# A change to a kernel

A Trainium2 kernel in raw Bass for eight cores. Each change is traced through the code before it is run; then its result is given, and at the end why.

## The inputs

From the reference program:

~~~python
kernel_name = 'mk_prb_d2_jaxref_r8_466ff4'
~~~

The reference program's inputs, by name, type and shape, before any split over the cores:

~~~text
L0_attn_u: float32 [2, 1024, 256]
L0_attn_W_in: float32 [256, 1288]
L0_attn_conv_w: float32 [768, 4]
L0_attn_conv_b: float32 [768]
L0_attn_dt_bias: float32 [8]
L0_attn_A_log: float32 [8]
L0_attn_D_param: float32 [8]
L0_attn_norm_w: float32 [512]
L0_attn_W_out: float32 [512, 256]
L0_ffn_w_gate_up: float32 [2048, 256]
L0_ffn_w_proj: float32 [256, 1024]
L1_attn_W_qkv: float32 [768, 256]
L1_attn_b_qkv: float32 [768]
L1_attn_W_out: float32 [256, 256]
L1_attn_b_out: float32 [256]
L1_ffn_weight: float32 [256, 256]
L1_ffn_bias: float32 [256]
L1_ffn_ln_gamma: float32 [256]
L1_ffn_ln_beta: float32 [256]
~~~

## The kernel

This version passes the check below. Parts that the changes do not touch are left out, as marked.

~~~python
from contextlib import ExitStack
import concourse.bass as bass
from concourse import mybir
F32 = mybir.dt.float32
BF16 = mybir.dt.bfloat16
F16 = mybir.dt.float16
ALU = mybir.AluOpType
ACT = mybir.ActivationFunctionType
AX = mybir.AxisListType
P = 128
B, L, D = 2, 1024, 256
NCORES = 8
KD = D // P
SPAN = 512
SPANS = L // SPAN
TT = SPAN // P
NT = L // P
DI, DS, NH, HD, TAPS = 512, 128, 8, 64, 4
CONV = DI + 2 * DS
NXC, NZ = CONV // P, DI // P
FH = 1024
NJ = FH // P
GROUP = 64
AH, AD = 16, 16
HG = 4
# ... lines 26 to 32 stand in the diff
SHARE = NCORES // B
QN = L // SHARE
QS = QN // SPANS
QB = P // SHARE
UNIT_TILES = [[[0], [1, 3], [2]], [[0], [1], [2], [3], [4], [5, 7], [6]]]
# ... lines 38 to 43 stand in the diff
def maximum_steps():
    def look(part, gr):
        return [("look", part, HG * gr + h) for h in range(HG)]
# ... lines 47 to 65 left out
        steps.extend(step for at, step in due if at == n)
# ... lines 67 to 96 left out
QK_COLS = [2 * QS, SPAN, SPAN]
# ... lines 98 to 119 left out
LAST_TILES = [range(0, 2), range(2, 3), range(3, TT)]
# ... lines 121 to 130 left out
def build(nc, u, W_in, conv_w, conv_b, dt_bias, A_log, D_param, norm_w, W_out0, w_gate_up, w_proj,
          W_qkv, b_qk, b_v, W_out1, b_out1, w_ffn, b_ffn, gamma, beta, own, unseen1, unseen2, out):
    with ExitStack() as ctx:
        def sb(name, shape, dt=F32):
# ... lines 135 to 141 stand in the diff
        wqkvT = sb("wqkvT", [P, KD, 3 * D])
        wo1T = sb("wo1T", [P, GROUPS, D])
        wfT = sb("wfT", [P, KD, D], BF16)
        identf = sb("identf", [P, P])
        identb = sb("identb", [P, P], BF16)
        upper = sb("upper", [P, P])
# ... lines 148 to 150 left out
        sums_of = sb("sums_of", [P, P])
# ... lines 152 to 166 stand in the diff
        gam = sb("gam", [P, KD])
        bet = sb("bet", [P, KD])
        x = sb("x", [P, NT, D])
        xn = sb("xn", [P, TT, D])
        xnT = sb("xnT", [P, KD, SPAN])
# ... lines 172 to 186 left out
        kst = [m.bitcast(BF16).rearrange("p (h t) -> p h t", h=AH) for m in (arena_a[:, 3072:7168], arena_b[:, 0:4096])]
# ... lines 188 to 193 left out
        xs = xs_mem[:, :].rearrange("p (i t) -> p i t", i=NXC)
# ... lines 195 to 204 left out
        h32 = sb("h32", [P, 3, SPAN])
        hsq = sb("hsq", [P, 2, SPAN])
        hacc = sb("hacc", [P, SPAN])
        btok, gm = arena_d[:, 0:128], arena_d[:, 128:256]
        xw, sdec = arena_d[:, 768:1280], arena_d[:, 1280:1792]
        state = arena_d[:, 1792:2816].rearrange("p (m e) -> p m e", m=2)
# ... lines 211 to 214 left out
        qst = [m.bitcast(BF16).rearrange("p (h q) -> p h q", h=AH) for m in (
            h32[:, 0:2, :].rearrange("p a b -> p (a b)"), arena_d[:, 0:1024])]
        yacc = sb("yacc", [P, SPAN])
        junk = [m.bitcast(BF16) for m in (hacc[:, :], h32[:, 2, :])]
        mx = sb("mx", [P, 3, AH])
# ... lines 220 to 226 stand in the diff
        veps = sb("veps", [P, NT])
        rstd = sb("rstd", [P, NT])
# ... lines 229 to 233 left out
        bank_g = ctx.enter_context(nc.psum_tensor("bank_g", [P, 512], F32))
# ... lines 235 to 242 stand in the diff
    sem = g.sem
# ... lines 244 to 261 left out
    ld_gu, ld_win, ld_conv, ld_small, ld_ffn = (
        [sem(f"ld_gu{i}") for i in range(pieces)], sem("ld_win"), sem("ld_conv"), sem("ld_small"), sem("ld_ffn"))
# ... lines 264 to 268 left out
    cleared, made, aexp_ready, nega_ready = sem("cleared"), sem("made"), sem("aexp_ready"), sem("nega_ready")
    first_stat, first_var, first_rstd, first_xn = sem("first_stat"), sem("first_var"), sem("first_rstd"), sem("first_xn")
    wo0_scaled, bo_joined, bv_wide, bv_full, bo_ready = (
# ... lines 272 to 285 stand in the diff
            sp.dma_start(dst, src).then_inc(ld_conv, 16)
        sp.dma_start(stage[2].rearrange("p (j d) -> p j d", d=D), g.w_proj.rearrange("(j p) d -> p j d", p=P)).then_inc(ld_gu[2], 16)
        sp.dma_start(st_f, g.w_ffn.rearrange("(k p) o -> p k o", p=P)).then_inc(ld_ffn, 16)
        for dst, src in (
            (g.wo0[:, :, :], g.W_out0.rearrange("(i p) n -> p i n", p=P)),
            (g.wqkvT[:, :, :], g.W_qkv.rearrange("(k p) n -> p k n", p=P)),
            (g.wo1T[:, :, :].rearrange("p g n -> p (g n)"), g.W_out1),
            (g.sel[:, :], g.own),
            (g.mask1[:, :], g.unseen1),
# ... lines 295 to 303 left out
        ):
            sp.dma_start(dst, src).then_inc(ld_small, 16)
    def small_loaded(engine):
        engine.wait_ge(ld_small, 16 * small_loads)
    def constants(pool):
# ... lines 309 to 315 stand in the diff
        pool.memset(ones, 1.0).then_inc(cleared, 1)
        pool.memset(g.raw[0][:, :, 0:3], 0.0).then_inc(cleared, 1)
        pool.wait_ge(cleared, cleared_count)
        for block, (base, step) in enumerate(((GROUP - 1, -1), (-GROUP, 1))):
            cols = slice(GROUP * block, GROUP * (block + 1))
            pool.affine_select(out=g.pairs[:, cols], in_=g.pairs[:, cols], compare_op=ALU.is_ge, fill=0.0, base=base,
                               pattern=[[0, GROUP]], channel_multiplier=step).then_inc(made, 1)
        pool.affine_select(out=g.identf[:, :], in_=g.identf[:, :], compare_op=ALU.not_equal, fill=1.0, base=0,
                           pattern=[[-1, P]], channel_multiplier=1).then_inc(made, 1)
        pool.affine_select(out=g.upper[:, :], in_=g.upper[:, :], compare_op=ALU.is_ge, fill=0.0, base=0,
                           pattern=[[1, P]], channel_multiplier=-1).then_inc(made, 1)
# ... lines 327 to 333 stand in the diff
        engine.wait_ge(made, made_count)
# ... lines 335 to 412 left out
        nc.vector.tensor_reduce(fsum, st_f, AX.XY, ALU.add, apply_absolute_value=True).then_inc(fsum_ready, 1)
# ... lines 414 to 441 left out
    cols = slice(TT * s, TT * (s + 1))
# ... lines 443 to 449 left out
def one_sequence(nc, m):
    g = type("Mem", (), m)
    sem = g.sem
    x_loaded, x_out = [sem("x_loaded0"), sem("x_loaded1")], sem("x_out")
    setup = setup_weights(nc, g)
    ln_stat, ln_var, ln_rstd, xn_ready = sem("ln_stat"), sem("ln_var"), sem("ln_rstd"), sem("xn_ready")
# ... lines 456 to 462 stand in the diff
        sem("conv_first"), sem("conv_tap"), sem("xs_ready"), sem("halo_ready"))
    decay_rel, decay_ready, edec_ready, wend_diff, wend_exp = (
        sem("decay_rel"), sem("decay_ready"), sem("edec_ready"), sem("wend_diff"), sem("wend_exp"))
    cdec_ready, over_chunk = sem("cdec_ready"), sem("over_chunk")
    x_turned, bg_ready, s_full, y_full = sem("x_turned"), sem("bg_ready"), sem("s_full"), sem("y_full")
    xdt_ready, bg_read, xw_ready, m_ready = (
        sem("xdt_ready"), sem("bg_read"), sem("xw_ready"), sem("m_ready"))
    sdec_ready, state_ready, yv_ready, yf_ready = sem("sdec_ready"), sem("state_ready"), sem("yv_ready"), sem("yf_ready")
    hhi_ready, hlo_ready = sem("hhi_ready"), sem("hlo_ready")
    hsq_ready, hacc_ready = sem("hsq_ready"), sem("hacc_ready")
# ... lines 473 to 480 stand in the diff
    q_loaded = [sem(f"q_loaded{s}") for s in range(SPANS)]
    k_loaded = [[sem(f"k_loaded{s}_{f}") for f in range(2)] for s in range(SPANS)]
    m_loaded = [sem(f"m_loaded{n}") for n in range(2 + GROUPS)]
    max_joined = sem("max_joined")
    st_full, exp_done, pv_done = sem("st_full"), sem("exp_done"), sem("pv_done")
    osb_ready, normalised = sem("osb_ready"), sem("normalised")
    bt_full, bt_read = sem("bt_full"), sem("bt_read")
# ... lines 488 to 504 left out
    def bank_of(tile):
        return mm[:, slot_of(place[tile]), :]
    def filled(engine, tile):
        engine.wait_ge(mm_full, place[tile] + 1)
    def evacuated(engine, tile):
        n = place[tile]
        engine.wait_ge(act_read if ring[n] == "act" else dve_read, reads(n, ring[n]))
    def ring_free(pe, tile):
        before = [n for n in range(place[tile]) if slot_of(n) == slot_of(place[tile])]
        if before:
            evacuated(pe, order[before[-1]])
# ... lines 516 to 520 left out
    def bank_t_read(engine, what, n):
        engine.wait_ge(bt_read, turns.index((what, n)) + 1)
# ... lines 523 to 526 left out
    def own_tokens(s):
# ... lines 528 to 538 stand in the diff
    fin = [mm[:, 3, 0:D], mm[:, 0, 0:D]]
    layer0_done = ("mix", SPANS - 1, TT - 1)
    with nc.Block() as block:
        @block.sync
        def _(sp):
# ... lines 544 to 600 stand in the diff
            sp.dma_start(xout[:, 1, :], g.out_sb[:, 1, :]).then_inc(x_out, 16)
            sp.wait_ge(x_out, 16 * SPANS)
        @block.gpsimd
        def _(pool):
# ... lines 605 to 686 left out
            for f in range(TT):
                if f == 0:
                    pool.wait_ge(ln_rstd, 2 + len(LAST_TILES))
                pool.memset(g.kst[1][KROWS:KROWS + MROWS, HG * f:HG * (f + 1), :], 1.0).then_inc(stack_ones, 1)
            pool.wait_ge(stack_ones, 2 * TT)
            third_part(3)
# ... lines 693 to 712 stand in the diff
                nc.scalar.activation(g.wend[:, 1, :], g.wend[:, 0, :], ACT.Exp).then_inc(wend_exp, 1)
                if c:
                    act.wait_ge(sdec_ready, c)
                nc.scalar.activation(g.wend[:, 2, :], g.bca[c % 2][:, :, P - 1], ACT.Exp).then_inc(over_chunk, 1)
            def decay_between(c):
# ... lines 718 to 723 stand in the diff
                nc.scalar.activation(g.edec[c % 2], g.bca[c % 2], ACT.Exp).then_inc(edec_ready, 1)
            def take_turned(s, k):
                tile = ("turn", s, k)
# ... lines 727 to 731 left out
                if k == KD - 1:
                    for kk in range(KD):
                        nc.scalar.copy(g.xhi[:, kk, :], bank_of(("turn", s, kk))).then_inc(act_read, 1)
            def take_dt(s):
                tile = ("dt", s, 0)
                filled(act, tile)
# ... lines 738 to 746 stand in the diff
                nc.scalar.activation(g.dtv[:, 1, :], g.dtv[:, 1, :], ACT.Ln, bias=1.0).then_inc(dt_act, 1)
# ... lines 748 to 785 left out
            def second_part(s, idx):
                qn = 3 * s + idx
                evacuated(act, ("k" if qn % 3 else "q", qn // 3, qn % 3))
                n, idx = QK_COLS[qn % 3], qn % 3
                nc.scalar.copy(qkp(g, idx, 1)[:, 0:n], g.hsq[:, qn % 2, 0:n]).then_inc(q2_ready, 1)
            def take_qk(s, idx):
# ... lines 792 to 798 stand in the diff
                                                    ACT.Identity, bias=g.bqk[:, f:f + 1])
                else:
                    last = nc.scalar.activation(qkp(g, idx, 0), bank_of(tile), ACT.Identity, bias=g.bqk[:, 1 + idx:2 + idx])
                last.then_inc(q1_ready, 1)
# ... lines 803 to 812 stand in the diff
            for k in range(KD):
# ... lines 814 to 830 left out
            for s in range(SPANS):
                decay_exponents(TT * s, range(NH))
# ... lines 833 to 838 stand in the diff
                        act.wait_ge(yf_ready, TT * s)
                    nc.scalar.activation(g.zs[:, i, :], bank_of(("z", s, i)), ACT.Silu).then_inc(act_read, 1)
# ... lines 841 to 864 left out
                for j in range(NJ):
# ... lines 866 to 873 left out
                    for i in range(2 * j, min(2 * j + 2, NXC)):
# ... lines 875 to 880 stand in the diff
                    if c:
# ... lines 882 to 925 left out
        def _(dve):
# ... lines 927 to 932 left out
            def low_turned(s):
                for k in range(KD):
# ... lines 935 to 949 stand in the diff
                dve.wait_ge(conv_first, cn + 1)
                if i == 0 and s:
                    nc.vector.tensor_copy(g.raw[1][:, :, 0:3], g.raw[0][:, :, SPAN:SPAN + 3]).then_inc(halo_ready, 1)
# ... lines 953 to 959 left out
            def convolve_pair(first):
# ... lines 961 to 964 left out
                for w in range(TAPS - 1):
                    for m, i in enumerate(pair):
                        if w:
                            dve.wait_ge(conv_tap, 3 * first + 2 * (w - 1) + m + 1)
                        nc.vector.scalar_tensor_tensor(
# ... lines 970 to 975 stand in the diff
                nc.vector.tensor_tensor(g.wend[:, 0, :], g.bca[c % 2][:, :, P - 1], g.dtok[:, c % TT, 0:NH],
# ... lines 977 to 991 left out
            def gate_output(c):
# ... lines 993 to 996 left out
                for i in range(NZ):
                    nc.vector.scalar_tensor_tensor(
                        out=g.yv[:, i, :], in0=g.xs[:, i, P * cc:P * (cc + 1)], scalar=g.dpar[:, i:i + 1],
                        in1=bank_y[:, P * i:P * (i + 1)], op0=ALU.mult, op1=ALU.add).then_inc(yv_ready, 1)
                dve.wait_ge(yv_ready, NZ * (c + 1))
                if s and cc == 0:
                    filled(dve, ("mix", s - 1, TT - 1))
# ... lines 1004 to 1009 stand in the diff
                    nc.vector.tensor_tensor(g.sdec[:, :].rearrange("p (h e) -> p h e", h=NH),
                                            g.state[:, (c - 1) % 2, :].rearrange("p (h e) -> p h e", h=NH),
                                            g.wend[:, 2, :].unsqueeze(2).broadcast_to(wide_h), ALU.mult).then_inc(sdec_ready, 1)
# ... lines 1013 to 1017 left out
            def third_part(qn):
                n, idx = QK_COLS[qn % 3], qn % 3
# ... lines 1020 to 1114 left out
            work = {"turn": lambda s, _: low_turned(s), "dt": lambda s, _: step_sizes(s), "conv": convolve,
                    "turnq": lambda s, _: low_own(s), "k": split_qk, "q": split_qk,
                    "third": lambda s, i: third_part(3 * s + i), "look": maximum, "split": split_first,
                    "max": lambda _, n: take_max(n), "proj": add_projected}
            def by_token(s):
# ... lines 1120 to 1129 stand in the diff
            setup.to_bf16_early(dve, 0)
            setup.to_bf16_early(dve, 1)
# ... lines 1132 to 1152 left out
            for s in range(SPANS):
# ... lines 1154 to 1163 left out
                def steps_times_x(c):
                    cc = c % TT
                    dve.wait_ge(x_turned, c + 1)
                    if c >= 2:
                        dve.wait_ge(y_full, c - 1)
                    nc.vector.tensor_tensor(g.xdt[c % 2].rearrange("p (h e) -> p h e", h=NH),
# ... lines 1170 to 1175 stand in the diff
                        dve.wait_ge(s_full, c)
                    nc.vector.tensor_tensor(g.xw[:, :].rearrange("p (h e) -> p h e", h=NH),
                                            g.xdt[c % 2].rearrange("p (h e) -> p h e", h=NH),
                                            g.wend[:, 1, :].unsqueeze(2).broadcast_to(wide_h), ALU.mult).then_inc(xw_ready, 1)
                def mask_and_decay(c):
                    dve.wait_ge(decay_ready, c + 1)
                    dve.wait_ge(bg_read, 2 * (c + 1))
                    nc.vector.tensor_tensor(g.decay[c % 2], g.decay[c % 2],
                                            g.gm[:, :].unsqueeze(1).broadcast_to([P, NH, P]), ALU.mult).then_inc(m_ready, 1)
# ... lines 1185 to 1206 stand in the diff
                        else:
# ... lines 1208 to 1226 left out
                for cc in range(TT):
# ... lines 1228 to 1233 left out
                    if cc:
                        decay_rows(c)
                        mask_and_decay(c)
# ... lines 1237 to 1247 stand in the diff
                        state_rows(c + 1)
# ... lines 1249 to 1317 left out
        def _(pe):
            def turn(out, src):
                rows = src.shape[0]
                return nc.tensor.transpose(out, src, g.identf[0:rows, 0:rows])
# ... lines 1322 to 1331 left out
            def project(tile, c0, cols):
                ring_free(pe, tile)
                pe.wait_ge(xnT_ready, KD * (tile[1] + 1))
                for k in range(KD):
# ... lines 1336 to 1341 stand in the diff
                    for k in range(KD):
                        for part in (g.xhi, g.xlo):
                            last = nc.tensor.matmul(bank_of(tile), g.wguT[:, k, col:col + P], part[:, k, :],
                                                    start=(k == 0 and part is g.xhi), stop=(k == KD - 1 and part is g.xlo))
                    last.then_inc(mm_full, 1)
            def project_hidden(s, i):
                tile, cols = ("proj", s, i), slice(P * i, P * (i + 1))
# ... lines 1349 to 1385 left out
            def mix(s, i):
# ... lines 1387 to 1396 left out
                last.then_inc(mm_full, 1)
# ... lines 1398 to 1406 stand in the diff
                    pe.wait_ge(hss_var, SPANS)
                    pe.wait_ge(bg_read, 2 * NT)
                    pe.wait_ge(yv_ready, NZ * NT)
# ... lines 1410 to 1416 left out
            def turn_max(n):
                rows = MROWS * len(batch(n)[1])
                bank_t_free(pe, "max", n)
                pe.wait_ge(m_split, 4 * (n + 1))
                nc.tensor.transpose(bank_t[:, :].bitcast(BF16)[0:rows, 0:P], g.mparts[:, n % 2, 0:rows],
# ... lines 1422 to 1428 stand in the diff
                    "v": lambda _, t: value_tile(t), "max": lambda _, n: turn_max(n)}
            def sum_partitions(acc, at, done):
# ... lines 1431 to 1434 left out
            setup.group_sums(pe, 0)
# ... lines 1436 to 1452 stand in the diff
                cols = slice(P * cc, P * (cc + 1))
                pe.wait_ge(xs_ready, NXC * (s + 1))
                if c:
                    pe.wait_ge(xdt_ready, c)
# ... lines 1457 to 1463 stand in the diff
                    pe.wait_ge(yss_var, 1)
                if cc == 2:
                    pe.wait_ge(hacc_ready, NJ * (s + 1))
# ... lines 1467 to 1473 stand in the diff
                if i == 0:
# ... lines 1475 to 1480 left out
            for s in range(SPANS):
# ... lines 1482 to 1495 left out
                for cc in range(TT):
                    c, cols = TT * s + cc, slice(P * cc, P * (cc + 1))
# ... lines 1498 to 1508 stand in the diff
                        for kind, span, i in FILLERS[s][cc][1]:
# ... lines 1510 to 1515 left out
                    for h in range(NH):
                        i, half = divmod(h, 2)
                        dst = bank_y[HD * half:HD * (half + 1), P * i:P * (i + 1)]
# ... lines 1519 to 1528 left out
                if s == 0:
                    for i in range(TT):
# ... lines 1531 to 1537 stand in the diff
            for kind, span, i in AFTER_NORM:
# ... lines 1539 to 1545 left out
            def scores_less_max(n):
                T, gr, tiles = UNITS[n]
# ... lines 1548 to 1558 left out
                at, diagonal = 0, []
                for kt in tiles:
                    q0, nq = queries(T, kt)
                    for h in range(HG):
# ... lines 1563 to 1569 stand in the diff
                    at += nq
                for at in diagonal:
# ... lines 1572 to 1575 left out
            def values(n):
                T, gr, tiles = UNITS[n]
# ... lines 1578 to 1625 left out
def qkp(g, slot, part):
    v = g.arena_a[:, 0:3072].bitcast(BF16)
    at = (3 * slot + part) * SPAN
    return v[:, at:at + SPAN]
def xn_of(g, s):
    return g.xnT if s == 0 else g.xparts[:, :].bitcast(F32).rearrange("p (k t) -> p k t", k=KD)
def kernel(L0_attn_u, L0_attn_W_in, L0_attn_conv_w, L0_attn_conv_b, L0_attn_dt_bias, L0_attn_A_log,
# ... lines 1633 to 1639 left out
    def by_partition(v):
        return _np.asarray(v).reshape(-1, P).T
    def by_head(v):
# ... lines 1643 to 1662 stand in the diff
        "w_ffn": _np.asarray(L1_ffn_weight).T,
# ... lines 1664 to 1688 left out
~~~

## The check

Each version is built for the chip and then run in the instruction-level simulator with its race detector on. The run must end, and the outputs must be finite and agree with the reference within bounds. A version can fail by a data race, a semaphore race, a deadlock, NaN or inf, wrong values, a read of memory that it has not written, or a refusal by the build. The simulator fills memory that was never written with NaN and refuses most reads of bytes that still belong to an earlier tile.

## Change 1, to the kernel above

~~~diff
--- before.py
+++ after.py
@@ -26,7 +26,6 @@
 GROUPS = AH // HG
 VW = 32
 BLOCKS = [(0, 2), (1, 1), (2, 0), (0, 1), (1, 0), (0, 0)]
-RUNS = [(0, 3), (3, 2), (5, 1)]
 KROWS = len(BLOCKS) * AD
 MROWS = 3
 NEG = -1.0e30
@@ -38,6 +37,8 @@
 UNITS = [(T, gr, tiles) for T in range(SPANS) for gr in range(GROUPS) for tiles in UNIT_TILES[T]]
 CLOSES = [n for n, unit in enumerate(UNITS) if n + 1 == len(UNITS) or UNITS[n + 1][:2] != unit[:2]]
 NPROB = 6
+def q_place(head):
+    return 2 * (head % (AH // 2)) + head // (AH // 2)
 def queries(T, kt):
     first = QB * (kt % TT) if kt // TT == T else 0
     return first, QS - first
@@ -135,7 +136,7 @@
             return ctx.enter_context(nc.sbuf_tensor(name, shape, dt))
         def sem(name):
             return ctx.enter_context(nc.semaphore(name))
-        win = sb("win", [P, KD, 2 * DI + 2 * DS + NH])
+        win = sb("win", [P, KD, 2 * DI + 2 * DS + VW])
         wguT = sb("wguT", [P, KD, 2 * FH], BF16)
         wpT = sb("wpT", [P, NJ, D], BF16)
         wo0 = sb("wo0", [P, NZ, D])
@@ -152,15 +153,15 @@
         ones1 = sb("ones1", [P, 1])
         pairs = sb("pairs", [P, P], BF16)
         fstat = sb("fstat", [P, 3])
-        astat = sb("astat", [NH, 2])
+        astat = sb("astat", [P, 2])
         mhalf = sb("mhalf", [P, NT])
-        restart = sb("restart", [NH, SPAN])
+        all_ones = sb("all_ones", [P, P])
         cw = sb("cw", [P, NXC, TAPS])
         cb = sb("cb", [P, NXC])
         nw = sb("nw", [P, NZ])
         dpar = sb("dpar", [P, NZ])
-        dtb = sb("dtb", [NH, 1])
-        nega = sb("nega", [NH, 1])
+        dtb = sb("dtb", [P, 1])
+        nega = sb("nega", [P, 1])
         bqk = sb("bqk", [P, 4])
         bv = sb("bv", [P, GROUPS])
         bo = sb("bo", [P, D])
@@ -220,7 +221,7 @@
         nm = sb("nm", [MROWS * AH, 2, P], BF16)
         mrest = sb("mrest", [P, 2, AH])
         mparts = sb("mparts", [P, 2, MROWS * AH], BF16)
-        dtv = h32[0:NH, :, :]
+        dtv = h32[:, :, 0:P]
         dtok = sb("dtok", [P, TT, 2 * NH])
         stats = sb("stats", [P, NT, 6])
         mv = sb("mv", [P, NT, 2])
@@ -235,8 +236,6 @@
         bank_y = ctx.enter_context(nc.psum_tensor("bank_y", [P, 512], F32))
         bank_s = ctx.enter_context(nc.psum_tensor("bank_s", [P, 512], F32))
         acum_d = nc.dram_tensor("acum_d", [NT, NH * P], F32).ap()
-        k_d = nc.dram_tensor("k_d", [AH, 3 * AD, L], BF16).ap()
-        q_d = nc.dram_tensor("q_d", [AH, 3 * AD, QN], BF16).ap()
         body = locals()
         one_sequence(nc, body)
 def setup_weights(nc, g):
@@ -272,14 +271,14 @@
         sem("wo0_scaled"), sem("bo_joined"), sem("bv_wide"), sem("bv_full"), sem("bo_ready"))
     first_x = g.x[:, 0:TT, :]
     conv_loads, small_loads = 4, 14
-    cleared_count, made_count = 9, 7
+    cleared_count, made_count = 10, 6
     def load(sp, x_loaded):
         gu = g.w_gate_up.rearrange("(k p) h -> k p h", p=P)
         xin = g.u.rearrange("(t p) d -> p t d", p=P)
         sp.dma_start(g.x[:, 0:TT, :], xin[:, 0:TT, :]).then_inc(x_loaded[0], 16)
         sp.dma_start(stage[0], gu[0]).then_inc(ld_gu[0], 16)
         sp.dma_start(stage[1], gu[1]).then_inc(ld_gu[1], 16)
-        sp.dma_start(g.win[:, :, :], g.W_in.rearrange("(k p) n -> p k n", p=P)).then_inc(ld_win, 16)
+        sp.dma_start(g.win[:, :, 0:2 * DI + 2 * DS + NH], g.W_in.rearrange("(k p) n -> p k n", p=P)).then_inc(ld_win, 16)
         sp.dma_start(g.x[:, TT:2 * TT, :], xin[:, TT:2 * TT, :]).then_inc(x_loaded[1], 16)
         for dst, src in ((g.cw[:, :, :].rearrange("p i w -> p (i w)"), g.conv_w), (g.cb[:, :], g.conv_b),
                          (g.dtb[:, :], g.dt_bias), (alog, g.A_log)):
@@ -309,7 +308,8 @@
         pool.memset(g.identf[:, :], 0.0).then_inc(cleared, 1)
         pool.memset(g.pairs[:, :], 1.0).then_inc(cleared, 1)
         pool.memset(g.upper[:, :], 1.0).then_inc(cleared, 1)
-        pool.memset(g.restart[:, :], 1.0).then_inc(cleared, 1)
+        pool.memset(g.win[:, :, 2 * DI + 2 * DS + NH:], 0.0).then_inc(cleared, 1)
+        pool.memset(g.all_ones[:, :], 1.0).then_inc(cleared, 1)
         pool.memset(g.sums_of[:, :], 0.0).then_inc(cleared, 1)
         pool.memset(g.ones1[:, :], 1.0).then_inc(cleared, 1)
         pool.memset(g.mhalf[:, :], -0.5).then_inc(cleared, 1)
@@ -327,7 +327,6 @@
         by_head = g.sums_of[:, :].rearrange("p (h r) -> p h r", h=HG)
         pool.affine_select(out=by_head, in_=by_head, compare_op=ALU.not_equal, fill=1.0, base=-AD,
                            pattern=[[-VW, HG], [0, VW]], channel_multiplier=1).then_inc(made, 1)
-        pool.memset(g.restart[:, :].rearrange("h (c t) -> h c t", t=P)[:, :, 0:1], 0.0).then_inc(made, 1)
         pool.wait_ge(made, made_count - 1)
         nc.gpsimd.tensor_copy(g.identb[:, :], g.identf[:, :]).then_inc(made, 1)
     def constants_made(engine):
@@ -456,7 +455,8 @@
     mm_full = sem("mm_full")
     act_read, dve_read = sem("act_read"), sem("dve_read")
     xnT_ready, xlo_ready = sem("xnT_ready"), sem("xlo_ready")
-    dt_act, dt_ready, acum_ready, acum_stored = sem("dt_act"), sem("dt_ready"), sem("acum_ready"), sem("acum_stored")
+    dt_act, dt_ready, acum_ready = sem("dt_act"), sem("dt_ready"), sem("acum_ready")
+    acum_stored = [sem(f"acum_stored{cc}") for cc in range(TT)]
     bca_loaded = [sem("bca_loaded0"), sem("bca_loaded1")]
     dtok_turned, dtok_ready = sem("dtok_turned"), sem("dtok_ready")
     conv_first, conv_tap, xs_ready, halo_ready = (
@@ -473,8 +473,7 @@
     ysq_ready, ysq2_ready, yacc_ready = sem("ysq_ready"), sem("ysq2_ready"), sem("yacc_ready")
     hss_full, hss_var, hss_rstd = sem("hss_full"), sem("hss_var"), sem("hss_rstd")
     yss_full, yss_var, yss_rstd = sem("yss_full"), sem("yss_var"), sem("yss_rstd")
-    q1_ready, q2_ready, q3_ready, qk_stored = (
-        sem("q1_ready"), sem("q2_ready"), sem("q3_ready"), [sem(f"qk_stored{k}") for k in range(3)])
+    q1_ready, q2_ready, q3_ready = sem("q1_ready"), sem("q2_ready"), sem("q3_ready")
     v_const, v_full, v_read = sem("v_const"), sem("v_full"), sem("v_read")
     xqT_ready, xgf_ready, xghi_ready, xglo_ready = sem("xqT_ready"), sem("xgf_ready"), sem("xghi_ready"), sem("xglo_ready")
     stack_ones = sem("stack_ones")
@@ -528,11 +527,6 @@
         return g.xgf[:, s, :, :].rearrange("p k q -> p (k q)")
     def batch(n):
         return (0, range(AH // 2 * n, AH // 2 * (n + 1))) if n < 2 else (1, range(HG * (n - 2), HG * (n - 1)))
-    def store_max(engine, n):
-        T, heads = batch(n)
-        bank_t_read(engine, "max", n)
-        engine.dma_start(g.qst[T][KROWS:KROWS + MROWS, heads.start:heads.stop, :],
-                         g.nm[0:MROWS * len(heads), n % 2, :]).then_inc(m_loaded[n], 16)
     xout = g.out.rearrange("(t p) d -> p t d", p=P)
     bank_t, bank_g, bank_y, bank_s, mm = g.bank_t, g.bank_g, g.bank_y, g.bank_s, g.mm
     score_banks = [bank_g, bank_y, mm[:, 2, :]]
@@ -544,57 +538,55 @@
             setup.load(sp, x_loaded)
             for s in range(SPANS):
                 sp.wait_ge(acum_ready, s + 1)
-                sp.dma_start(g.acum_d[TT * s:TT * (s + 1), :].rearrange("c (h t) -> h c t", h=NH),
-                             g.dtv[:, 1, :].rearrange("h (c t) -> h c t", t=P)).then_inc(acum_stored, 16)
-                sp.wait_ge(acum_stored, 16 * (s + 1))
+                for cc in range(TT):
+                    sp.dma_start(g.acum_d[TT * s + cc, :].rearrange("(h t) -> h t", h=NH),
+                                 g.dtv[VW * cc:VW * cc + NH, 1, :]).then_inc(acum_stored[cc], 16)
                 for cc in range(TT):
                     c = TT * s + cc
+                    sp.wait_ge(acum_stored[cc], 16 * (s + 1))
                     if c >= 2:
-                        sp.wait_ge(edec_ready, c - 1)
+                        sp.wait_ge(edec_ready, c - 2)
                         sp.wait_ge(decay_ready, c - 1)
                         sp.wait_ge(wend_diff, c - 1)
                         sp.wait_ge(over_chunk, c - 1)
                     sp.dma_start(g.bca[c % 2].rearrange("p h t -> p (h t)"), g.acum_d[c, :].partition_broadcast(P)).then_inc(
                         bca_loaded[c % 2], 16)
-            def load_rows(dst, src, cols, heads, loaded, from_end):
-                for first, count in RUNS:
-                    rows = slice(AD * (3 - count), 3 * AD) if from_end else slice(0, AD * count)
-                    sp.dma_start(dst[AD * first:AD * (first + count), heads, :],
-                                 src[heads, rows, cols].rearrange("h a t -> a h t")).then_inc(loaded, 16)
-            def load_q(s):
+            part_ready = (q1_ready, q2_ready, q3_ready)
+            def stack_q(s):
+                for part in range(3):
+                    sp.wait_ge(part_ready[part], 3 * s + 1)
+                    for block, (of_q, _) in enumerate(BLOCKS):
+                        if of_q == part:
+                            sp.dma_start(g.qst[s][AD * block:AD * (block + 1), :, :],
+                                         qkp(g, 0, part)[:, 0:2 * QS]).then_inc(q_loaded[s], 16)
+            def stack_k(s, f):
+                for part in range(3):
+                    sp.wait_ge(part_ready[part], 3 * s + f + 2)
+                    for block, (_, of_k) in enumerate(BLOCKS):
+                        if of_k == part:
+                            sp.dma_start(g.kst[s][AD * block:AD * (block + 1), AH // 2 * f:AH // 2 * (f + 1), :],
+                                         qkp(g, 1 + f, part)).then_inc(k_loaded[s][f], 16)
+            def store_max(n):
+                T, heads = batch(n)
+                bank_t_read(sp, "max", n)
+                places = slice(q_place(heads.start), q_place(heads.stop - 1) + 1, 2)
+                sp.dma_start(g.qst[T][KROWS:KROWS + MROWS, places, :],
+                             g.nm[0:MROWS * len(heads), n % 2, :]).then_inc(m_loaded[n], 16)
+            for s in range(SPANS):
                 if s:
                     evacuated(sp, layer0_done)
-                sp.wait_ge(qk_stored[0], 16 * 6 * (s + 1))
-                load_rows(g.qst[s], g.q_d, slice(QS * s, QS * (s + 1)), slice(0, AH), q_loaded[s], False)
-            def load_k(s, f):
-                sp.wait_ge(qk_stored[1 + f], 16 * 3 * (s + 1))
-                load_rows(g.kst[s], g.k_d, slice(SPAN * s, SPAN * (s + 1)), slice(AH // 2 * f, AH // 2 * (f + 1)),
-                          k_loaded[s][f], True)
-            def store_qk(s, idx):
-                k_cols, q_cols = slice(SPAN * s, SPAN * (s + 1)), slice(QS * s, QS * (s + 1))
-                for part, ready in enumerate((q1_ready, q2_ready, q3_ready)):
-                    sp.wait_ge(ready, 3 * s + idx + 1)
-                    if idx:
-                        sp.dma_start(g.k_d[AH // 2 * (idx - 1):AH // 2 * idx, AD * (2 - part):AD * (3 - part), k_cols],
-                                     qkp(g, idx, part)).then_inc(qk_stored[idx], 16)
-                    else:
-                        for f in range(2):
-                            sp.dma_start(g.q_d[AH // 2 * f:AH // 2 * (f + 1), AD * part:AD * (part + 1), q_cols],
-                                         qkp(g, idx, part)[:, QS * f:QS * (f + 1)]).then_inc(qk_stored[idx], 16)
-            for s in range(SPANS):
-                store_qk(s, 0)
-                store_qk(s, 1)
-                if s == 0:
+                else:
                     sp.wait_ge(xs_ready, NXC * SPANS)
                     sp.wait_ge(hsq_ready, (NJ - 1) * SPANS)
                     sp.wait_ge(hhi_ready, NJ * SPANS)
                     sp.wait_ge(hlo_ready, NJ * SPANS)
-                load_q(s)
+                stack_q(s)
                 if s:
-                    store_max(sp, 0)
-                load_k(s, 0)
-                store_qk(s, 2)
-                load_k(s, 1)
+                    store_max(0)
+                stack_k(s, 0)
+                stack_k(s, 1)
+            for n in range(1, 2 + GROUPS):
+                store_max(n)
             sp.wait_ge(fin_ready, 1)
             sp.dma_start(xout[:, 0, :], g.out_sb[:, 0, :]).then_inc(x_out, 16)
             sp.wait_ge(fin_ready, 2)
@@ -693,20 +685,20 @@
             third_part(4)
             low_own(1)
             third_part(5)
-            for n in range(1, 2 + GROUPS):
-                store_max(pool, n)
         @block.scalar
         def _(act):
             def decay_exponents(c, heads):
                 cc, s = c % TT, c // TT
                 act.wait_ge(bca_loaded[c % 2], 16 * (c // 2 + 1))
-                act.wait_ge(dtok_ready, 2 * (s + 1))
+                act.wait_ge(dtok_ready, s + 1)
                 if c >= 2:
                     act.wait_ge(y_full, c - 1)
                 for h in heads:
                     nc.scalar.activation(g.decay[c % 2][:, h, :], g.bca[c % 2][:, h, :], ACT.Relu, scale=-1.0,
                                          bias=g.dtok[:, cc, h:h + 1]).then_inc(decay_rel, 1)
             def decay_to_end(c):
+                if c == NT - 1:
+                    return
                 act.wait_ge(wend_diff, c + 1)
                 if c:
                     act.wait_ge(xw_ready, c)
@@ -718,6 +710,8 @@
                 act.wait_ge(decay_rel, NH * (c + 1))
                 nc.scalar.activation(g.decay[c % 2], g.decay[c % 2], ACT.Exp, scale=-1.0).then_inc(decay_ready, 1)
             def decay_from_start(c):
+                if c == 0:
+                    return
                 act.wait_ge(bca_loaded[c % 2], 16 * (c // 2 + 1))
                 if c >= 2:
                     act.wait_ge(y_full, c - 1)
@@ -738,9 +732,8 @@
                 if s:
                     act.wait_ge(hacc_ready, NJ * s)
                     act.wait_ge(hlo_ready, NJ * s)
-                nc.scalar.activation(g.dtv[:, 0, :], bank_of(tile)[0:NH, :], ACT.Identity, bias=g.dtb[:, 0:1]).then_inc(act_read, 1)
-                evacuated(act, tile)
-                nc.scalar.activation(g.dtv[:, 1, :], g.dtv[:, 0, :], ACT.Abs).then_inc(dt_act, 1)
+                nc.scalar.activation(g.dtv[:, 1, :], bank_of(tile)[:, 0:P], ACT.Abs, bias=g.dtb[:, 0:1]).then_inc(dt_act, 1)
+                nc.scalar.activation(g.dtv[:, 0, :], bank_of(tile)[:, 0:P], ACT.Relu, bias=g.dtb[:, 0:1]).then_inc(act_read, 1)
                 act.wait_ge(dt_act, 3 * s + 1)
                 nc.scalar.activation(g.dtv[:, 1, :], g.dtv[:, 1, :], ACT.Exp, scale=-1.0).then_inc(dt_act, 1)
                 act.wait_ge(dt_act, 3 * s + 2)
@@ -792,7 +785,7 @@
                 tile, qn, n = ("k" if idx else "q", s, idx), 3 * s + idx, QK_COLS[idx]
                 filled(act, tile)
                 if s:
-                    act.wait_ge(qk_stored[idx], 16 * (3 if idx else 6) * s)
+                    act.wait_ge(k_loaded[0][idx - 1] if idx else q_loaded[0], 16 * len(BLOCKS))
                 if idx == 0:
                     for f in range(2):
                         last = nc.scalar.activation(qkp(g, idx, 0)[:, QS * f:QS * (f + 1)], bank_of(tile)[:, QS * f:QS * (f + 1)],
@@ -803,10 +796,15 @@
             take = {"turn": take_turned, "dt": lambda s, _: take_dt(s), "conv": take_conv,
                     "turn1": take_turned1, "own": take_own_tokens, "turnq": take_own, "k": take_qk, "q": take_qk, "second": second_part,
                     "v": lambda _, t: take_values(t)}
+            def load_exponentials():
+                nc.scalar.preload_act_table_set("natural_log_exp_and_others")
+            def load_silu():
+                nc.scalar.preload_act_table_set("silu_and_others")
             def fill_in(steps):
                 for kind, span, i in steps:
                     if kind in take:
                         take[kind](span, i)
+            load_exponentials()
             setup.sizes(act, 0)
             setup.signs(act, 0)
             setup.means(act, 0)
@@ -833,6 +831,7 @@
                 decay_to_end(TT * s)
                 decay_from_start(TT * s)
                 decay_between(TT * s)
+                load_silu()
                 for i in range(NZ):
                     filled(act, ("z", s, i))
                     if s:
@@ -875,6 +874,7 @@
                         take_xs(i)
                     decay_exponents(TT * s + 1, [j])
                 high_part(NJ - 1)
+                load_exponentials()
                 square(NJ - 1)
                 def output_squares(c):
                     act.wait_ge(yf_ready, c + 1)
@@ -935,15 +935,13 @@
                     evacuated(dve, ("turn", s, k))
                     nc.vector.tensor_tensor(g.xlo[:, k, :], g.xnT[:, k, :], g.xhi[:, k, :], ALU.subtract).then_inc(xlo_ready, 1)
             def step_sizes(s):
-                dve.wait_ge(dt_act, 3 * s + 1)
-                nc.vector.tensor_scalar(g.dtv[:, 0, :], g.dtv[:, 0, :], 0.0, None, ALU.max).then_inc(dt_ready, 1)
-                dve.wait_ge(dt_ready, 3 * s + 1)
+                evacuated(dve, ("dt", s, 0))
                 dve.wait_ge(dt_act, 3 * s + 3)
                 nc.vector.tensor_tensor(g.dtv[:, 2, :], g.dtv[:, 0, :], g.dtv[:, 1, :], ALU.add).then_inc(dt_ready, 1)
-                dve.wait_ge(dt_ready, 3 * s + 2)
+                dve.wait_ge(dt_ready, 2 * s + 1)
                 nc.vector.tensor_scalar(g.dtv[:, 0, :], g.dtv[:, 2, :], g.nega[:, 0:1], None, ALU.mult).then_inc(dt_ready, 1)
-                dve.wait_ge(dt_ready, 3 * s + 3)
-                nc.vector.tensor_tensor_scan(g.dtv[:, 1, :], g.restart[:, :], g.dtv[:, 0, :], 0.0, ALU.mult, ALU.add).then_inc(acum_ready, 1)
+                dve.wait_ge(dt_ready, 2 * s + 2)
+                nc.vector.tensor_tensor_scan(g.dtv[:, 1, :], g.all_ones[:, :], g.dtv[:, 0, :], 0.0, ALU.mult, ALU.add).then_inc(acum_ready, 1)
             def convolve(s, i):
                 cn = NXC * s + i
                 evacuated(dve, ("conv", s, i))
@@ -970,6 +968,8 @@
                             out=g.cv[:, i, :], in0=g.raw[0][:, i, w:w + SPAN], scalar=g.cw[:, i, w:w + 1],
                             in1=g.cv[:, i, :], op0=ALU.mult, op1=ALU.add).then_inc(conv_tap, 1)
             def end_decay(c):
+                if c == NT - 1:
+                    return
                 dve.wait_ge(bca_loaded[c % 2], 16 * (c // 2 + 1))
                 if c:
                     dve.wait_ge(wend_exp, c)
@@ -1004,6 +1004,8 @@
                 nc.vector.tensor_tensor(g.yf[:, :, P * cc:P * (cc + 1)], g.yv[:, :, :],
                                         g.zs[:, :, P * cc:P * (cc + 1)], ALU.mult).then_inc(yf_ready, 1)
             def decay_state(c):
+                if c == NT - 1:
+                    return
                 dve.wait_ge(over_chunk, c + 1)
                 if c:
                     dve.wait_ge(state_ready, c)
@@ -1120,10 +1122,10 @@
                 dve.wait_ge(dtok_turned, s + 1)
                 if s:
                     dve.wait_ge(decay_rel, NH * TT * s)
-                turned = bank_g[:, 0:TT * 2 * NH].rearrange("p (c a) -> p c a", a=2 * NH)
-                nc.vector.tensor_copy(g.dtok[:, :, 0:NH], turned[:, :, 0:NH]).then_inc(dtok_ready, 1)
-                nc.vector.tensor_copy(g.dtok[:, :, NH:2 * NH], turned[:, :, NH:2 * NH]).then_inc(dtok_ready, 1)
-                dve.wait_ge(dtok_ready, 2 * (s + 1))
+                turned = bank_g[:, 0:2 * P].rearrange("p (a c r) -> p a c r", a=2, c=TT)
+                nc.vector.tensor_copy(g.dtok[:, :, :].rearrange("p c (a h) -> p a c h", a=2),
+                                      turned[:, :, :, 0:NH]).then_inc(dtok_ready, 1)
+                dve.wait_ge(dtok_ready, s + 1)
                 end_decay(TT * s)
             setup.first_norm_stats(dve, x_loaded)
             setup.first_norm(dve)
@@ -1170,6 +1172,8 @@
                                             bank_t[:, :].rearrange("p (h e) -> p h e", h=NH),
                                             g.dtok[:, cc, NH:2 * NH].unsqueeze(2).broadcast_to(wide_h), ALU.mult).then_inc(xdt_ready, 1)
                 def state_rows(c):
+                    if c == NT - 1:
+                        return
                     dve.wait_ge(wend_exp, c + 1)
                     dve.wait_ge(xdt_ready, c + 1)
                     if c:
@@ -1185,22 +1189,25 @@
                 def decay_rows(c):
                     cc = c % TT
                     dve.wait_ge(xs_ready, NXC * (c // TT + 1))
-                    dve.wait_ge(edec_ready, c + 1)
+                    dve.wait_ge(edec_ready, c)
                     cT = g.xs[:, NXC - 1, P * cc:P * (cc + 1)].unsqueeze(1).broadcast_to([P, NH, P])
                     nc.vector.tensor_tensor(g.edec[c % 2], g.edec[c % 2], cT, ALU.mult).then_inc(cdec_ready, 1)
                 def keys_of_state(c):
                     dve.wait_ge(bg_ready, c + 1)
                     if c:
                         dve.wait_ge(m_ready, c)
-                    nc.vector.tensor_copy(g.btok[:, :], bank_g[:, 0:P]).then_inc(bg_read, 1)
-                    nc.vector.tensor_tensor(g.gm[:, :], bank_g[:, P:2 * P], g.upper[:, :], ALU.mult).then_inc(bg_read, 1)
+                    if c < NT - 1:
+                        nc.vector.tensor_copy(g.btok[:, :], bank_g[:, 0:P]).then_inc(bg_read, 1)
+                    nc.vector.tensor_tensor(g.gm[:, :], bank_g[:, P:2 * P], g.upper[:, :], ALU.mult).then_inc(
+                        bg_read, 1 if c < NT - 1 else 2)
                 for j in range(NJ):
                     hn = NJ * s + j
                     evacuated(dve, ("gate", s, j))
                     filled(dve, ("up", s, j))
                     if j == 0:
                         dve.wait_ge(dtok_turned, s + 1)
-                        dve.wait_ge(acum_stored, 16 * (s + 1))
+                        for stored in acum_stored:
+                            dve.wait_ge(stored, 16 * (s + 1))
                     if hn >= 3:
                         if (hn - 3) % NJ:
                             dve.wait_ge(hsq_ready, (NJ - 1) * ((hn - 3) // NJ) + (hn - 3) % NJ)
@@ -1237,11 +1244,12 @@
                         gate_output(c - 1)
                     for kind, span, i in FILLER_WORK[s][cc][0]:
                         work[kind](span, i)
-                    dve.wait_ge(s_full, c + 1)
-                    dve.wait_ge(sdec_ready, c + 1)
-                    if c >= 2:
-                        dve.wait_ge(y_full, c - 1)
-                    nc.vector.tensor_tensor(g.state[:, c % 2, :], g.sdec[:, :], bank_s[:, :], ALU.add).then_inc(state_ready, 1)
+                    if c < NT - 1:
+                        dve.wait_ge(s_full, c + 1)
+                        dve.wait_ge(sdec_ready, c + 1)
+                        if c >= 2:
+                            dve.wait_ge(y_full, c - 1)
+                        nc.vector.tensor_tensor(g.state[:, c % 2, :], g.sdec[:, :], bank_s[:, :], ALU.add).then_inc(state_ready, 1)
                     if cc + 1 < TT:
                         decay_state(c + 1)
                         steps_times_x(c + 1)
@@ -1336,6 +1344,15 @@
                     last = nc.tensor.matmul(bank_of(tile)[0:cols, :], g.win[:, k, c0:c0 + cols], g.xnT[:, k, :],
                                             start=(k == 0), stop=(k == KD - 1))
                 last.then_inc(mm_full, 1)
+            def project_steps(s, _):
+                tile, c0 = ("dt", s, 0), 2 * DI + 2 * DS
+                ring_free(pe, tile)
+                pe.wait_ge(xnT_ready, KD * (s + 1))
+                for k in range(KD):
+                    for cc in range(TT):
+                        last = nc.tensor.matmul(bank_of(tile)[VW * cc:VW * (cc + 1), 0:P], g.win[:, k, c0:c0 + VW],
+                                                g.xnT[:, k, P * cc:P * (cc + 1)], start=(k == 0), stop=(k == KD - 1))
+                last.then_inc(mm_full, 1)
             def swiglu(s, j):
                 for tile, col in ((("gate", s, j), P * j), (("up", s, j), FH + P * j)):
                     ring_free(pe, tile)
@@ -1398,9 +1415,9 @@
             def scores_for_max(part, h):
                 tile, T, s = ("look", part, h), min(part, 1), part // 2
                 ring_free(pe, tile)
-                pe.wait_ge(q_loaded[T], 16 * len(RUNS))
-                pe.wait_ge(k_loaded[s][h // (AH // 2)], 16 * len(RUNS))
-                nc.tensor.matmul(bank_of(tile), g.qst[T][0:KROWS, h, :], g.kst[s][0:KROWS, h, :],
+                pe.wait_ge(q_loaded[T], 16 * len(BLOCKS))
+                pe.wait_ge(k_loaded[s][h // (AH // 2)], 16 * len(BLOCKS))
+                nc.tensor.matmul(bank_of(tile), g.qst[T][0:KROWS, q_place(h), :], g.kst[s][0:KROWS, h, :],
                                  start=True, stop=True).then_inc(mm_full, 1)
             def value_tile(t):
                 if t == 0:
@@ -1422,7 +1439,7 @@
                                     g.identb[:, :]).then_inc(bt_full, 1)
             fill = {"turn": lambda s, k: turn_tokens(("turn", s, k), 0),
                     "turn1": lambda s, k: turn_tokens(("turn1", s, k), 1 + s),
-                    "dt": lambda s, _: project(("dt", s, 0), 2 * DI + 2 * DS, NH),
+                    "dt": project_steps,
                     "conv": lambda s, i: project(("conv", s, i), DI + P * i, P),
                     "own": pick_own, "turnq": turn_own, "k": project_qk, "q": project_qk, "look": scores_for_max,
                     "proj": project_hidden, "mix": mix,
@@ -1436,17 +1453,15 @@
             for k in range(KD):
                 turn_tokens(("turn", 0, k), None)
             pe.wait_ge(setup.ld_win, 16)
-            project(("dt", 0, 0), 2 * DI + 2 * DS, NH)
+            project_steps(0, 0)
             def turn_steps(s):
                 pe.wait_ge(acum_ready, s + 1)
                 if s:
                     pe.wait_ge(bg_read, 2 * TT * s)
                 else:
                     pe.wait_ge(setup.scale_ready, 4 * setup.pieces)
-                for cc in range(TT):
-                    for half, row in ((0, 1), (NH, 2)):
-                        at = cc * 2 * NH + half
-                        last = turn(bank_g[:, at:at + NH], g.dtv[:, row, P * cc:P * (cc + 1)])
+                for a, row in enumerate((1, 2)):
+                    last = turn(bank_g[:, P * a:P * (a + 1)], g.dtv[:, row, :])
                 last.then_inc(dtok_turned, 1)
             def turn_chunk(c):
                 s, cc = divmod(c, TT)
@@ -1457,7 +1472,7 @@
                 for i in range(NZ):
                     last = turn(bank_t[:, P * i:P * (i + 1)], g.xs[:, i, cols])
                 last.then_inc(x_turned, 1)
-                pe.wait_ge(dtok_ready, 2 * (s + 1))
+                pe.wait_ge(dtok_ready, s + 1)
                 if c:
                     pe.wait_ge(bg_read, 2 * c)
                 if c == TT:
@@ -1467,7 +1482,8 @@
                     sum_partitions(g.hacc, HSUM, hss_full)
                 if cc == 3:
                     pe.wait_ge(hss_var, s + 1)
-                turn(bank_g[:, 0:P], g.xs[:, NZ, cols])
+                if c < NT - 1:
+                    turn(bank_g[:, 0:P], g.xs[:, NZ, cols])
                 nc.tensor.matmul(bank_g[:, P:2 * P], g.xs[:, NZ, cols], g.xs[:, NZ + 1, cols],
                                  start=True, stop=True).then_inc(bg_ready, 1)
             for i in range(NXC):
@@ -1498,11 +1514,12 @@
                     for kind, span, i in FILLERS[s][cc][0]:
                         if kind in fill:
                             fill[kind](span, i)
-                    pe.wait_ge(xw_ready, c + 1)
-                    pe.wait_ge(bg_read, 2 * c + 1)
                     if c:
                         pe.wait_ge(state_ready, c)
-                    nc.tensor.matmul(bank_s[:, :], g.btok[:, :], g.xw[:, :], start=True, stop=True).then_inc(s_full, 1)
+                    if c < NT - 1:
+                        pe.wait_ge(xw_ready, c + 1)
+                        pe.wait_ge(bg_read, 2 * c + 1)
+                        nc.tensor.matmul(bank_s[:, :], g.btok[:, :], g.xw[:, :], start=True, stop=True).then_inc(s_full, 1)
                     if cc + 1 < TT:
                         turn_chunk(c + 1)
                     if cc + 1 < TT:
@@ -1531,7 +1548,7 @@
                         mix(0, i)
                         if i == 1:
                             pe.wait_ge(yacc_ready, TT)
-                            pe.wait_ge(dtok_ready, 4)
+                            pe.wait_ge(dtok_ready, 2)
                             sum_partitions(g.yacc, YSUM, yss_full)
             for t in range(TT):
                 value_tile(t)
@@ -1563,7 +1580,7 @@
                         head = HG * gr + h
                         last = nc.tensor.matmul(by_head[:, h, at:at + nq],
                                                 g.kst[kt // TT][0:KROWS + MROWS, head, P * (kt % TT):P * (kt % TT + 1)],
-                                                g.qst[T][0:KROWS + MROWS, head, q0:QS], start=(kt == tiles[0] and h == 0),
+                                                g.qst[T][0:KROWS + MROWS, q_place(head), q0:QS], start=(kt == tiles[0] and h == 0),
                                                 stop=(kt == tiles[-1] and h == HG - 1 and kt // TT < T))
                     if kt // TT == T:
                         diagonal.append(at)
@@ -1643,20 +1660,27 @@
         wide = _np.zeros((HG, VW, GROUPS, v.shape[1]), v.dtype)
         wide[:, :AD] = v.reshape(GROUPS, HG, AD, -1).transpose(1, 2, 0, 3)
         return wide
+    def by_chunk_head(v):
+        wide = _np.zeros((TT, VW), _np.asarray(v).dtype)
+        wide[:, :NH] = v
+        return wide.reshape(P, 1)
+    def row_by_row(v):
+        return _np.asarray(v).reshape(-1, AH // 2, AD).transpose(0, 2, 1).reshape(-1)
+    to_rows = _np.concatenate([row_by_row(_np.arange(2 * D)), _np.arange(2 * D, 3 * D)])
     laid = {
         "u": L0_attn_u,
         "W_in": L0_attn_W_in,
         "conv_w": _np.asarray(L0_attn_conv_w).reshape(NXC, P, TAPS).transpose(1, 0, 2).reshape(P, NXC * TAPS),
         "conv_b": by_partition(L0_attn_conv_b),
-        "dt_bias": _np.asarray(L0_attn_dt_bias).reshape(NH, 1),
-        "A_log": _np.asarray(L0_attn_A_log).reshape(NH, 1),
+        "dt_bias": by_chunk_head(L0_attn_dt_bias),
+        "A_log": by_chunk_head(L0_attn_A_log),
         "D_param": by_partition(_np.repeat(_np.asarray(L0_attn_D_param), HD)),
         "norm_w": by_partition(L0_attn_norm_w),
         "W_out0": L0_attn_W_out,
         "w_gate_up": _np.asarray(L0_ffn_w_gate_up).T,
         "w_proj": _np.asarray(L0_ffn_w_proj).T,
-        "W_qkv": _np.asarray(L1_attn_W_qkv).T,
-        "b_qk": by_partition(L1_attn_b_qkv[:2 * D]),
+        "W_qkv": _np.asarray(L1_attn_W_qkv)[to_rows].T,
+        "b_qk": by_partition(row_by_row(L1_attn_b_qkv[:2 * D])),
         "b_v": by_head(_np.asarray(L1_attn_b_qkv)[2 * D:, None]).reshape(P, GROUPS),
         "W_out1": by_head(_np.asarray(L1_attn_W_out).T).reshape(P, GROUPS * D),
         "b_out1": L1_attn_b_out,
~~~

### Trace

1. Hunks in order.
- RUNS goes; `q_place` arrives.
- `win` widens by 24 columns; `astat`, `dtb`, `nega` get 128 partitions; `restart` becomes `all_ones`.
- `dtv` is now `h32[:, :, 0:P]`.
- DRAM `k_d`, `q_d` go. `cleared_count` 10, `made_count` 6. The W_in load is narrowed and the pad is cleared.
- `acum_stored` becomes four semaphores; `qk_stored` goes; `store_max` moves to SP with stepped places.
- SP stacks q and k directly from SBUF.
- ACT: new dt chain, skips for chunks 0 and 7, table preloads.
- DVE: two-step dt chain, skips for chunk 7, one dtok copy, `bg_read` by 2.
- PE: `project_steps`, full transposes of dt, skips for chunk 7, `q_place`.
- Host: bias layout and row order of W_qkv.

2. Constants. Nine clears less `restart`, plus the pad and `all_ones`, give 10. The made list is pairs 2, identf, upper, sums_of, and the identb copy: 6, and `made_count - 1` = 5 precedes the copy. SBUF: +192 bytes for `win`, -2048 for `restart`, +512 for `all_ones`, so it shrinks. The pad memset writes columns 1288 to 1311 and the DMA writes 0 to 1287, which are disjoint. PE uses identf for the turns before `project_steps(0, 0)`; `made` follows `pool.wait_ge(cleared, cleared_count)`, so the pad is ordered too if PE takes that wait. The PE call is not printed.

3. Does `project_steps` keep its sums? Four groups interleave in one bank: k=0 for cc 0..3 with start, then k=1. Outputs lie on partitions 0, 32, 64 and 96, 32 each. The PSUM page of the Trainium skill limits a start's clearing to the bank × quadrants written, so each group clears only its own bits. Output start 96 with 32 columns is a legal column tile. One `mm_full` increment on the last matmul suffices, since matmuls complete in order.

4. dt chain, s=0. Abs reads all 128 partitions of the bank, all written, and gives `dt_act` 1; Relu gives `act_read`; Exp 2; Ln 3. DVE waits for `evacuated` and 3, then `dt_ready` 1, 2, then the scan. For s=1: 4, 5, 6 and 3, 4. Arithmetic: relu(v)+ln(1+exp(-|v|)) is softplus. Pad rows: v=0, dt=ln 2, A=exp(0), so finite. Each 32-row group is one chunk, so a scan with ones over 128 columns restarts naturally. `by_chunk_head` yields 4·32=128 rows. The nega setup is left out; it is not guessed at.

5. Could the wider `dtv` trample `h32`? For s=1 ACT waits for `hacc_ready` 8 and `hlo_ready` 8, which cover whole slots. In the other direction DVE at j==0 waits for `dtok_turned` and all four `stored` at 16(s+1). These cover PE's and the DMAs' reads.

6. dtok. The transpose puts token t on partition t and column 32c+r. `turned` as (a c r) takes 256 columns; a=0 is row 1 (sums), a=1 is row 2 (dt). The destination "p c (a h) -> p a c h" has shape [128,2,4,8], equal to the source. Counts: one per span, and waiters use s+1 and, at the end, 2. The bank is free by `bg_read` 8 for s=1 and `scale_ready` for s=0.

7. acum. Row c of `acum_d` is written from partitions 32cc..32cc+7 and waited on its own semaphore before the broadcast. Reload of `bca[c % 2]`: edec for chunk 0 is skipped, so chunk c-2 finished means count c-2: c=2 → 0, c=3 → 1, c=7 → 5. At c=2 chunk 0's other readers are covered by `decay_ready` 1, `wend_diff` 1 and `over_chunk` 1. `decay_rows(c)` waits for c, and the printed call is under `if cc:`. A call for chunk 0 in left-out lines cannot be excluded, but none is printed.

8. Skips at c=7. `wend_diff`, `wend_exp`, `over_chunk`, `xw_ready`, `s_full` and `sdec_ready` stop at 7. Printed waits: SP needs at most 6; ACT `xw_ready` c and `sdec_ready` c with c≤6; PE `state_ready` 7, which chunk 6 supplies. `bg_read` reaches 14 after chunk 6, and one increment of 2 makes 16 for `2 * NT` and `2 * (c + 1)`. The Trainium skill describes compute increments as by 1; whether the builder objects to 2 is not shown.

9. Dropping `xw_ready` at c=7 removes PE's visible proof that `xdt` of chunk 7 exists. DVE issues `steps_times_x(7)` at the end of iteration 6, ahead of `mask_and_decay(7)`, whose `m_ready` the y matmuls need for `decay`. The DVE queue is strict FIFO, so 8 on `m_ready` follows `xdt`. The PE wait itself lies in left-out lines. `bank_s` reuse: its last DVE read is chunk 6's, before `state_ready` 7, which PE waits for.

10. Stack layout. `row_by_row` gives partition p = 8a+h. q source order is (a,h,f,q); the destination [16,16,128] is (a, place, q), so place = 2h+f, which is `q_place(8f+h)`. For k the order (a,h,t) meets [16,8,512]. BLOCKS' q parts 0,1,2,0,1,0 and k parts 2,1,0,1,0,0 match what RUNS loaded. Six DMAs each: 96, the value PE waits for. The biases take the same permutation, and v rows stay in place. SBUF operands keep partitions in dim 0 on both sides with equal element counts; the passing `store_max` pairs [3,8,128] with 24 rows in the same manner. How the builder splits the unequal shapes is not printed.

11. Reuse of `qkp`. ACT at s=1 waits for `q_loaded[0]` or `k_loaded[0][idx-1]` at 96, which means all three parts were read. `second_part` follows on ACT, and `third_part`, whose waits are not printed, works from its result. Could this deadlock? `stack_q(0)` needs `hsq_ready` 14, `hhi_ready` 16 and `hlo_ready` 16, all from layer 0 of span 1. The q and k projections of span 1 need that layer's output, so ACT has passed those points already. No cycle.

12. `store_max` on SP. Batch 0: slice(0,15,2), 8 places; batch 1: slice(1,16,2), 8; batch 2: slice(0,7,2), 4; batch 4: slice(1,8,2), 4. `store_max(0)` keeps its place. Batches 1 to 5 follow `stack_k(1, 1)`, which waits for `q3_ready` 6; earlier they followed `third_part(5)` on the Pool queue, the same event. No new hold on PE appears. Stepped places of batch 4 interleave with places 0 to 6 that PE may be reading, but the elements are distinct.

13. Destination safety. `qst[0]` lies on `h32[:, 0:2]`; the SP waits cover the squares, high and low parts. For s=1 `evacuated(sp, layer0_done)` precedes both stacks. Writes now start after the first part rather than the third, yet layer 0 is covered by the explicit waits.

14. Tables. `load_silu` precedes the z Silu; `load_exponentials` follows the last high part. Abs, Relu and Identity are in both sets. The existence of the preload call and of set `silu_and_others` is not shown.

15. Weighing. No printed line yields a fault. The remaining risks are unseen waits with old counts, an increment of 2, the preload names, and the looser start of the stacks. The riskiest new access is the direct stack DMA out of `qkp`, closed by ACT's wait for 96. The forecast is a pass.

Verdict before the run: it passes the check (chance of passing: 77 in 100).

### Result

The version passed the check. It also gave the right result on a Trainium2 chip.

## Why change 1 passed

A near version failed with a data race:

~~~text
RaceCondition: Single-core race (core 0)
WRITE(h32) without proper synchronization with prior op READ(h32) which is PE instruction #681, but this WRITE is only synchronized with PE instructions through #680. The current op is SDMA packets on SWDGE queue 0 (qPoolDynamic) engines 0,1,2 (#0 on engine 0).
Prior Instruction I-3138 :  PE Matmult wait:S[exp_done]>=1 out=[dt.float32@bank_g_set:[[512, 128], [1, 128]]] in=[dt.bfloat16@h32_set+1024:[[3072, 99], [1, 128]], dt.bfloat16@arena_a_set+8192:[[18504, 99], [1, 128]]] start_tensor_calc=True stop_tensor_calc=False tile_size=(128, 128) tile_position=(0, 0) 
[cut]
~~~

From that version to this one:

~~~diff
--- before.py
+++ after.py
@@ -528,9 +528,4 @@
     def batch(n):
         return (0, range(AH // 2 * n, AH // 2 * (n + 1))) if n < 2 else (1, range(HG * (n - 2), HG * (n - 1)))
-    def store_max(engine, n):
-        T, heads = batch(n)
-        bank_t_read(engine, "max", n)
-        engine.dma_start(g.qst[T][KROWS:KROWS + MROWS, heads.start:heads.stop, :],
-                         g.nm[0:MROWS * len(heads), n % 2, :]).then_inc(m_loaded[n], 16)
     xout = g.out.rearrange("(t p) d -> p t d", p=P)
     bank_t, bank_g, bank_y, bank_s, mm = g.bank_t, g.bank_g, g.bank_y, g.bank_s, g.mm
@@ -691,6 +686,4 @@
             low_own(1)
             third_part(5)
-            for n in range(1, 2 + GROUPS):
-                store_max(pool, n)
         @block.scalar
         def _(act):
~~~

The place that could most easily break is the maximum rows in `qst`. They need exactly one writer, finished before PE reads. Here `for n in range(1, 2 + GROUPS): store_max(n)` stands only on SP, and `places = slice(q_place(heads.start), ...)` addresses the new head order.

The near version still had the Pool loop `store_max(pool, n)` and its helper. The message names a WRITE(h32) on `qPoolDynamic` against a PE read of 99 partitions, which is `KROWS + MROWS` = 96 + 3. The read starts at `h32_set+1024`, place 8 of 128 columns, which is `q_place(4)`. The Pool store for batch 1 writes `heads.start:heads.stop`, places 8 to 15, so it hits that place.

Both writers increment the same `m_loaded[n]` by 16, and both wait only for `bank_t_read`. Nothing holds the Pool write behind the read; PE's own wait on `m_loaded` is not printed. The old helper also ignores `q_place`, so it would put batch 1's rows in some wrong places (values not run). The rule is from the message: a write must be ordered after the prior read. The DMA page adds that only the full completion count shows that data has landed, so 16 on a count that two stores in flight share cannot say whose data did.

The trace in hindsight. The forecast was right. Step 12 decided it: it recomputed the stepped places and followed the move from Pool to SP, though it never asked whether the old writer was gone. Step 15 ranked another access, the stack DMA out of `qkp`, as riskiest. Steps 2, 4, 7, 9 and 11 rested partly on left-out lines. The pass settles, for the builder and simulator, the increment of 2, the preload names and the unequal DMA shapes; the chip run separately gave the right result.

To carry over. When a DMA store moves from one queue to another and its placement changes too, check that the old call is gone, since a second store sharing the completion semaphore can land after the reader was released.
